# A change to a kernel

A Trainium2 kernel in raw Bass. Each change is traced through the code before it is run; then its result is given, and at the end why.

## The inputs

From the reference program:

~~~python
kernel_name = 'mk_decoder_postln_d2_seqx_r8_714a7e'
~~~

The reference program's inputs, by name, type and shape:

~~~text
x: float32 [8, 128, 256]
ctx_2048: float32 [8, 128, 256]
fside_S2_0: float32 [128]
L0_attn_w_qkv: float32 [256, 6144]
L0_attn_w_o: float32 [2048, 256]
L0_xattn_ssm_kernel: float32 [16, 256]
L0_xattn_D: float32 [16]
L0_ffn_gate: float32 [256, 32]
L0_ffn_gate_up_proj: float32 [32, 256, 192]
L0_ffn_down_proj: float32 [32, 96, 256]
L1_attn_wq: float32 [256, 256]
L1_attn_wk: float32 [64, 256]
L1_attn_wv: float32 [64, 256]
L1_attn_wo: float32 [256, 256]
L1_xattn_k: float32 [16, 256]
L1_ffn_Wg: float32 [704, 256]
L1_ffn_Wu: float32 [704, 256]
L1_ffn_Wd: float32 [256, 704]
L1_ffn_Wr: float32 [8, 256]
L1_ffn_Ag: float32 [8, 16, 256]
L1_ffn_Bg: float32 [8, 704, 16]
L1_ffn_Au: float32 [8, 16, 256]
L1_ffn_Bu: float32 [8, 704, 16]
L1_ffn_Ad: float32 [8, 16, 704]
L1_ffn_Bd: float32 [8, 256, 16]
~~~

## The kernel

This version passes the check below. Parts that the changes do not touch are left out, as marked.

~~~python
from contextlib import ExitStack
import concourse.bass as bass
from concourse import mybir
F32 = mybir.dt.float32
F32R = mybir.dt.float32r
BF16 = mybir.dt.bfloat16
U32 = mybir.dt.uint32
ALU = mybir.AluOpType
ACT = mybir.ActivationFunctionType
AX = mybir.AxisListType.X
P = 128
B, S, D = 8, 128, 256
DK = D // P
TOK = B * S
HALF = TOK // 2
# ... lines 16 to 20 left out
NQ, NKV, HD = 32, 8, 8
# ... lines 22 to 39 left out
Q_W, Q_WS, K_W, K_WS, V_W, O_W = 0, D, 2 * D, 3 * D, 4 * D, 4 * D + NKV * HD
Q_COLS = O_W + D
C_ID, C_COS, C_SIN, C_CAUSAL, C_HQ = 0, P, 2 * P, 3 * P, 4 * P
# ... lines 43 to 83 left out
def decoder_layers(nc, x_nat, x_t, ctx_t, w_attn0, wo_attn0, toep0, skip0, w_res, w_moe, w_down0, sel3, w_attn1, toep1, bias1,
                   w_ffn1, w_low, sel_low, w_bd, consts, out):
    with ExitStack() as ctx:
        def sb(name, shape, dt=F32):
            return ctx.enter_context(nc.sbuf_tensor(name, shape, dt))
        def sem(name):
            return ctx.enter_context(nc.semaphore(name))
        bank = ctx.enter_context(nc.psum_tensor("bank", [P, 8, 512], F32))
        xN = sb("xN", [P, B, D])
        rN = sb("rN", [P, B, D])
        xT = sb("xT", [P, DK, TOK])
# ... lines 95 to 98 left out
        agh = sb("agh", [P, DK, 2 * P], F32R)
        agl = sb("agl", [P, DK, 2 * P], F32R)
        bd = sb("bd", [P, D])
        ring = sb("ring", [P, 2, A_WO])
        outring = sb("outring", [P, 2, D])
        ringh = sb("ringh", [P, 2, A_WO], F32R)
        ringl = sb("ringl", [P, 2, A_WO], F32R)
# ... lines 106 to 111 stand in the diff
        ident = cst[:, C_ID:C_ID + P]
        lowraw = sb("lowraw", [P, 2, LOW])
        SF = sb("SF", [P, 2, 512])
        HB = sb("HB", [P, 2, 512])
        m1 = sb("m1", [P, B])
        r1 = sb("r1", [P, B])
# ... lines 118 to 127 left out
        hbase = [[xT[:, f // 2, (f % 2) * 512:(f % 2 + 1) * 512] for f in range(4)], [HB[:, f, :] for f in range(2)]]
        hbase[0] += [rN[:, 2 * f:2 * f + 2, :].rearrange("p a d -> p (a d)") for f in range(2)]
        hbase[1] += [lowraw[:, 0, f * 512:(f + 1) * 512] for f in range(4)]
        with ExitStack() as last_stage:
# ... lines 132 to 145 left out
            wrep = [rN[:, B // 2:B, :].rearrange("p n (c r) -> p (n c) r", r=RANK), wrep1[:]]
        with ExitStack() as first_stages:
            def sb_first(name, shape, dt=F32R):
                return first_stages.enter_context(nc.sbuf_tensor(name, shape, dt))
            sb_first("arena_start", [P, SHARED - 4 * HALF], F32)
            HTh = sb_first("HTh", [P, 2, HALF])
            HTl = sb_first("HTl", [P, 2, HALF])
# ... lines 153 to 158 left out
        cT = sb("cT", [P, DK, B, S])
        wq1 = sb("wq1", [P, DK, Q_COLS])
# ... lines 161 to 221 left out
        x_in = sem("x_in")
        xt_in = [sem("xt_in0"), sem("xt_in1")]
        first_in = [sem("first_q"), sem("first_k")]
        const_in = sem("const_in")
# ... lines 226 to 256 left out
        out0_banks = sem("out0_banks")
        sum_done = sem("sum_done")
        ln_var = sem("ln_var")
        ln_sd = sem("ln_sd")
        ln_scale = sem("ln_scale")
        ln_x0 = sem("ln_x0")
# ... lines 263 to 265 left out
        xt_act = sem("xt_act")
# ... lines 267 to 317 left out
        wo_done = sem("wo_done")
        wo_added = sem("wo_added")
# ... lines 320 to 352 left out
        dve_chain = sem("dve_chain")
# ... lines 354 to 367 left out
        def _(sp):
            def load_x(j):
                half = slice(j * HALF, (j + 1) * HALF)
                sp.dma_start(xT[:, :, half], x_t[:, half].rearrange("(k p) t -> p k t", p=P)).then_inc(xt_in[j], 16)
# ... lines 372 to 388 left out
            sp.dma_start(cst[:], consts).then_inc(const_in, 16)
            sp.dma_start(dskip[:], skip0.partition_broadcast(P)).then_inc(skip0_in, 16)
            sp.dma_start(xN[:], x_nat).then_inc(x_in, 16)
            sp.dma_start(cT[:], ctx_t.rearrange("(k p) b s -> p k b s", p=P)).then_inc(ctx_in, 16)
            sp.dma_start(wres[:], w_res).then_inc(wres_in, 16)
            sp.dma_start(wq1[:], w_attn1).then_inc(wq1_in, 16)
# ... lines 395 to 414 left out
            def load_factors(n):
                if n >= 3:
                    sp.wait_ge(h_done, 2 * n - 4)
                for e in range(n * P // INTER, (n * P + P - 1) // INTER + 1):
                    first, end = max(0, e * INTER - n * P), min(P, (e + 1) * INTER - n * P)
# ... lines 420 to 459 left out
            sp.wait_ge(ln_x0, 24)
            sp.dma_start(out[:, B // 2:B, :], xN[:, B // 2:B, :]).then_inc(out_done, 16)
            for first, end, _ in LAST_UNITS:
                sp.wait_ge(ln_x1, 20 + end)
                sp.dma_start(out[:, first:end, :], xN[:, first:end, :]).then_inc(out_done, 16)
            sp.wait_ge(out_done, 16 * (1 + len(LAST_UNITS)))
        @block.gpsimd
        def _(pool):
# ... lines 468 to 475 left out
            for part in range(3):
                pool.wait_ge(hi_first, part + 1)
                cols = slice(part * D, (part + 1) * D)
# ... lines 479 to 495 left out
            def conv_products(layer, h, slot, left, right):
                pool.wait_ge(conv_done, count(2 * (CH * layer + h - 1)))
                for m in range(DK):
                    a = left[:, m, :, bass.ds(CI * h, CI)].unsqueeze(2).broadcast_to([P, B, CI, CI])
                    c = right[:, m, :, bass.ds(CI * h, CI)].unsqueeze(3).broadcast_to([P, B, CI, CI])
                    o = pairs[layer][:, slot, m, :].rearrange("p (b j i) -> p b j i", b=B, j=CI)
                    pool.tensor_tensor(o, a, c, ALU.mult).then_inc(kv_done, 1)
            xTv = xT[:].rearrange("p k (b s) -> p k b s", b=B)
            def conv_fix(h, slot):
                pool.wait_ge(toep_in[slot], 4 * (h - slot) + 16)
                pool.wait_ge(diag_done, h + 1)
                pool.tensor_tensor(toep[:, slot, 0:P], toep[:, slot, 0:P], diag[:, slot, :], ALU.add)\
# ... lines 508 to 513 left out
            for h in range(CH):
                if h == 2:
                    pool.wait_ge(xt_act, 4)
# ... lines 517 to 521 left out
            split_moe(1, 1)
            pool.wait_ge(wq1_in, 16)
            keys = [wq1[:, k, K_W:V_W].rearrange("p (g q d) -> p g q d", q=REP, d=HD)[:, :, 0, :] for k in range(DK)]
            def compact(w):
                return w[:, K_W:K_W + P].rearrange("p (g d) -> p g d", d=HD)
            for k in range(DK):
                pool.tensor_copy(wqh[k][:, 0:2 * D], wq1[:, k, 0:2 * D])
# ... lines 529 to 534 stand in the diff
            pool.tensor_copy(identb[:], ident).then_inc(const_conv, 1)
            def routed(k):
                n, j = DOWN_ORDER[k] // 2, DOWN_ORDER[k] % 2
                pool.wait_ge(route_in[n % 3], 32 * (n // 3 + 1))
                pool.wait_ge(gu_done, DOWN_ORDER[k] + 1)
                if k >= 2:
                    pool.wait_ge(hl_done, k - 1)
                pool.tensor_tensor(HT[:, k % 2, :], H1[:, DOWN_ORDER[k] % LAG, :], factors[:, n % 3, j * HALF:(j + 1) * HALF],
                                   ALU.mult).then_inc(h_done, 1)
# ... lines 544 to 574 left out
            hq = cst[:, C_HQ:C_HQ + REP].unsqueeze(2).broadcast_to([P, REP, S])
            def rotate(g):
                r, j = g % 2, g // 2
                pool.wait_ge(rope_done, tabled("q", j, r, 1))
                b = slice(4 * j, 4 * j + 4)
                pool.tensor_tensor(TC[:, 0, r, b, :], TC[:, 0, r, b, :], TS[:, 0, r, b, :], ALU.add)\
                    .then_inc(rot_done, 1)
            def spread(b, r):
# ... lines 583 to 586 left out
                pool.tensor_tensor(ke[:, n % 4, :, :], TC[:, 1, r, b, :].unsqueeze(1).broadcast_to([P, REP, S]), hq,
                                   ALU.mult).then_inc(ke_done, 1)
            for r in range(2):
                ins = pool.tensor_tensor(choose[r].rearrange("p (m q d) -> p m q d", m=4, d=HD),
                                   ident[:, 32 * r:32 * r + 32].rearrange("p (m d) -> p m d", m=4).unsqueeze(2)
# ... lines 592 to 619 left out
            pool.wait_ge(xt_act, 16)
# ... lines 621 to 623 left out
            def scaled_products(m, j):
                batches = slice(j * B // 2, (j + 1) * B // 2)
                return pool.tensor_tensor(bx1v[:, m, batches, :], bx1[:, m, batches, :], xTv[:, m, batches, :], ALU.mult)
            def skip_products(m, j):
                sk = skr[:, m, j * CH * B // 2:(j + 1) * CH * B // 2].unsqueeze(2).broadcast_to([P, CH * B // 2, CI])
                batches = slice(j * B // 2, (j + 1) * B // 2)
# ... lines 630 to 663 left out
            for m in range(TOP1):
                pool.wait_ge(mask_evac, m + 1)
                for c in range(2 - m):
                    half = slice(c * HALF, (c + 1) * HALF)
                    for w in range(2):
                        pool.wait_ge(a_lo, 2 * c + w + 1)
                        pool.tensor_tensor(am[:, w, m, 1, half], ahl[:, w, 1, half].bitcast(F32), maskT[:, m, half],
                                           ALU.mult).then_inc(am_lo, 1)
            split_ffn1(2, 0)
            for q in range(TOP1):
                pool.wait_ge(picked, q + 1)
                pool.tensor_copy(wrep[q], (hit1, rest1)[q][:].rearrange("p b e -> p (b e)").unsqueeze(2)
                                 .broadcast_to([P, B * NE1, RANK])).then_inc(wrep_done, 1)
# ... lines 677 to 679 left out
        def _(act):
            for part, arrived in enumerate((first_in[0], first_in[1], ring_in[0])):
                act.wait_ge(arrived, 16)
                cols = slice(part * D, (part + 1) * D)
                act.activation(ringh[:, 0, cols], ring[:, 0, cols], ACT.Copy).then_inc(hi_first, 1)
            def evac_q(h, slot, j):
                first = isinstance(h, int) and h == 0
                act.wait_ge(proj_done, FIRST.index(j) + 1 if first else 6 * h + 1 + j)
# ... lines 688 to 690 left out
            def evac_v(h, slot, j):
                first = isinstance(h, int) and h == 0
                act.wait_ge(proj_done, FIRST.index(4 + j) + 1 if first else 6 * h + 5 + j)
                act.wait_ge(vc_done, count(2 * (h - 1)))
                act.activation(VT[:, slot, j * HALF:(j + 1) * HALF], bank[:, FIRST_BANKS[4 + j] if first else j, :], ACT.Copy)\
                    .then_inc(act_evac, 1)
            def exps(h, j):
                act.wait_ge(nmax_done, 2 * h + j + 1)
                act.wait_ge(el_done, count(2 * (h - 1) + j + 1))
                for b in range(4 * j, 4 * j + 4):
                    ins = act.activation(E[:, b * S:(b + 1) * S], bank[:, 2 + j, (b % 4) * S:(b % 4 + 1) * S], ACT.Exp,
                                         bias=nmax[:, b:b + 1], scale=DH ** -0.5, accum_out=rowsum[:, b:b + 1])
                ins.then_inc(exp_done, 1)
            def high_e(h, j):
                act.wait_ge(en_done, 2 * h + j + 1)
                act.wait_ge(csum_done, count(2 * (h - 1) + j + 1))
                half = slice(j * HALF, (j + 1) * HALF)
                act.activation(Eh[:, half], E[:, half], ACT.Copy).then_inc(eh_done, 1)
            def high_v(h, j):
                act.wait_ge(vc_done, 2 * h + j + 1)
                act.wait_ge(out0_done, h)
                half = slice(j * HALF, (j + 1) * HALF)
                act.activation(VTch[:, half], VTc[:, half], ACT.Copy).then_inc(vh_done, 1)
            def high_out(n, slot, used, at):
                act.wait_ge(outring_in[slot], 8 * (n - slot) + 16)
                act.wait_ge(used, at)
                act.activation(outh[:, slot, :], outring[:, slot, :], ACT.Copy).then_inc(wo_hi, 1)
# ... lines 718 to 740 left out
            act.wait_ge(const_in, 16)
            for h in range(4):
                act.activation(diag[:, h, :], ident, ACT.Identity, scale=dskip[:, h:h + 1]).then_inc(diag_done, 1)
            two_at_a_time(act, NH, head)
            def evac_keys(j, r):
                act.wait_ge(qkv_psum, made("s", j, r))
# ... lines 747 to 753 stand in the diff
                    act.activation(sd[:, half], mv[:, half, 1], ACT.Sqrt, bias=eps[:, 0:1]).then_inc(ln_sd, 1)
                deviations(lead)
                act.wait_ge(ln_scale, layer_norm + 1)
                for i in range(B // 2):
                    b = lead * B // 2 + i
                    x = bank[:, 4 + b // 2, (b % 2) * D:(b % 2 + 1) * D] if summed else rN[:, b, :]
                    act.activation(xN[:, b, :], x, ACT.Identity, bias=shift[:, i:i + 1],
                                   scale=rstd[:, b:b + 1]).then_inc(ln_x0, 1)
                deviations(1 - lead)
                if not turn:
                    return
                for n, (k, j) in enumerate(((0, 0), (1, 0), (0, 1), (1, 1))):
                    if n == 2 and layer_norm == 2:
# ... lines 767 to 774 stand in the diff
            def skip_diagonal(h):
# ... lines 776 to 782 stand in the diff
            def silu(i):
                act.wait_ge(g_done, i + 1)
                if i >= 2:
                    act.wait_ge(gu_done, i - 1)
                act.activation(SG[:, i % 2, :], bank[:, 3 * (i % 2), :], ACT.Silu).then_inc(silu_done, 1)
            def evac_router():
                act.wait_ge(rwt_psum, 1)
                act.activation(rwT[:, HALF:TOK], bank[0:NE0, 7, :], ACT.Copy).then_inc(rwt_done, 1)
            def high_half(i):
# ... lines 792 to 794 left out
                act.activation(HTh[:, i % 2, :], HT[:, i % 2, :], ACT.Copy).then_inc(hh_done, 1)
            def high_down(n):
                if n < 2:
                    high_out(NH + n, n % 2, out0_banks, 4)
# ... lines 799 to 802 left out
            act.activation(logitT, bank[:, 6, 0:2 * S], ACT.Copy).then_inc(lt_evac, 1)
# ... lines 804 to 817 left out
            norm_and_turn(2, high=True)
            def evac_pt(t):
# ... lines 820 to 822 left out
                act.activation(PT[t % 8], bank[:, 6 + t % 2, :], ACT.Copy).then_inc(turned_out, 1)
            def evac_y(n):
# ... lines 825 to 827 left out
                act.activation(SF[:, n % 2, :], bank[:, value_bank(n), :], ACT.Copy).then_inc(y_evac, 1)
            def evac_pair(q):
                act.wait_ge(y_psum, q + 1)
                if q >= 2:
                    act.wait_ge(wo_done, q - 1)
                act.activation(yT[q % 2].rearrange("p k b t -> p (k b t)"), bank[:, 5 + q // 3, :], ACT.Copy).then_inc(yt_evac, 1)
# ... lines 834 to 851 left out
            act.activation(sd[:, 0:B // 2], mv[:, 0:B // 2, 1], ACT.Sqrt, bias=eps[:, 0:1]).then_inc(ln_sd, 1)
            evac_pair(3)
            act.wait_ge(ln_scale, 4)
            for b in range(B // 2):
                act.activation(xN[:, b, :], rN[:, b, :], ACT.Identity, bias=shift[:, b:b + 1],
                               scale=rstd[:, b:b + 1]).then_inc(ln_x0, 1)
            act.wait_ge(ln_var, 8)
            act.activation(sd[:, B // 2:B], mv[:, B // 2:B, 1], ACT.Sqrt, bias=eps[:, 0:1]).then_inc(ln_sd, 1)
            for n, (k, j) in enumerate(((0, 0), (1, 0), (0, 1), (1, 1))):
                act.wait_ge(xt_psum, 12 + n + 1)
                act.activation(xT[:, k, j * HALF:(j + 1) * HALF], bank[:, 2 * k + j, :], ACT.Copy).then_inc(xt_act, 1)
# ... lines 863 to 873 left out
            def high_hidden(j):
# ... lines 875 to 877 left out
                act.activation(HSh[:, j % 4, :], HS[:, j % 4, :], ACT.Copy).then_inc(h_hi, 1)
            act.wait_ge(l1_psum, 1)
            act.activation(HS[:, 3, 0:2 * S], bank[:, 4, 2 * S:4 * S], ACT.Copy).then_inc(l1_evac, 1)
# ... lines 881 to 884 left out
            for m in range(TOP1):
                act.wait_ge(mask_psum, 2 * m + 2)
                act.activation(maskT[:, m, :], bank[:, 6 + m, :].bitcast(BF16), ACT.Copy).then_inc(mask_evac, 1)
# ... lines 888 to 894 left out
            for n in range(4):
                c, q = 1 - n // 2, n % 2
                act.wait_ge(wt_psum, n + 1)
                act.activation(WT[:, q, c * HALF:(c + 1) * HALF], bank[:, q, :], ACT.Copy).then_inc(wt_evac, 1)
            def last_deviations(n, first, end):
                act.wait_ge(ln_var, 11 + n)
                act.activation(sd[:, first:end], mv[:, first:end, 1], ACT.Sqrt, bias=eps[:, 0:1]).then_inc(ln_sd, 1)
            last_deviations(0, B // 2, B)
            act.wait_ge(ln_scale, 6)
            for b in range(B // 2, B):
                act.activation(xN[:, b, :], rN[:, b, :], ACT.Identity, bias=shift[:, b - B // 2:b - B // 2 + 1],
                               scale=rstd[:, b:b + 1]).then_inc(ln_x0, 1)
# ... lines 907 to 909 left out
        def _(dve):
            chained = [0]
            def link(ins):
                chained[0] += 1
                ins.then_inc(dve_chain, 1)
                dve.wait_ge(dve_chain, chained[0])
            for j in range(2):
                half = slice(j * HALF, (j + 1) * HALF)
                dve.wait_ge(xt_in[j], 16)
                for k in range(DK):
                    dve.tensor_copy(xTh[:, k, half], xT[:, k, half]).then_inc(x_high, 1)
# ... lines 921 to 925 left out
            dve.memset(eps[:], EPS).then_inc(eps_set, 1)
            dve.wait_ge(vn_ones, 1)
            dve.tensor_copy(ones[:], Vn[:, 0:P]).then_inc(ones_done, 1)
            def evac_k(h, slot, j):
                first = isinstance(h, int) and h == 0
                dve.wait_ge(proj_done, FIRST.index(2 + j) + 1 if first else 6 * h + 3 + j)
                dve.wait_ge(s_done, count(2 * (h - 1)))
                dve.tensor_copy(KT[:, slot, j * HALF:(j + 1) * HALF], bank[:, FIRST_BANKS[2 + j] if first else j, :]).then_inc(dve_evac, 1)
            def row_max(h, j):
# ... lines 935 to 938 left out
                dve.tensor_scalar(nmax[:, 4 * j:4 * j + 4], mx[:, 4 * j:4 * j + 4], -(DH ** -0.5), None, ALU.mult)\
                    .then_inc(nmax_done, 1)
            def recip(h, j):
                dve.wait_ge(exp_done, 2 * h + j + 1)
                dve.reciprocal(rinv[:, 4 * j:4 * j + 4], rowsum[:, 4 * j:4 * j + 4]).then_inc(rinv_done, 1)
                dve.wait_ge(rinv_done, 2 * h + j + 1)
                e = E[:, j * HALF:(j + 1) * HALF].rearrange("p (b k) -> p b k", b=4)
                dve.tensor_tensor(e, e, rinv[:, 4 * j:4 * j + 4].unsqueeze(2).broadcast_to([P, 4, S]), ALU.mult)\
                    .then_inc(en_done, 1)
            def low_e(h, j):
                dve.wait_ge(eh_done, 2 * h + j + 1)
                half = slice(j * HALF, (j + 1) * HALF)
                dve.tensor_tensor(El[:, half], E[:, half], Eh[:, half].bitcast(F32), ALU.subtract)\
                    .then_inc(el_done, 1)
            def low_v(h, j):
                dve.wait_ge(vh_done, 2 * h + j + 1)
                half = slice(j * HALF, (j + 1) * HALF)
                dve.tensor_tensor(VTcl[:, half], VTc[:, half], VTch[:, half].bitcast(F32), ALU.subtract)\
# ... lines 957 to 961 left out
            def scale_v(h, slot, j):
# ... lines 963 to 965 left out
                dve.tensor_tensor(VTc[:, j * HALF:(j + 1) * HALF], bank[:, 2 + j, :],
                                  VT[:, slot, j * HALF:(j + 1) * HALF], ALU.mult).then_inc(vc_done, 1)
# ... lines 968 to 983 left out
                    evac_k(h + 1, 1 - slot, 1)
                low_v(h, 0)
                scale_v(h, slot, 1)
                low_v(h, 1)
            evac_k(0, 0, 0)
            evac_k(0, 0, 1)
# ... lines 990 to 1019 stand in the diff
                                             bank[:, first_bank + q, :].rearrange("p (b d) -> p b d", b=2),
                                             xN[:, 2 * q:2 * q + 2, :], ALU.add)
                def statistics(j):
                    for b in range(4 * j, 4 * j + 4):
                        ins = dve.bn_stats(st[:, b, :], rN[:, b, :])
                    link(ins)
                    for b in range(4 * j, 4 * j + 4):
                        ins = dve.bn_aggr(mv[:, b, :], st[:, b, :])
                    ins.then_inc(ln_var, 1)
                def deviation_inverse(j):
                    half = slice(4 * j, 4 * j + 4)
                    dve.wait_ge(ln_sd, 2 * layer_norm + (j != lead) + 1)
                    link(dve.reciprocal(rstd[:, half], sd[:, half]))
                add(2 * lead)
                link(add(2 * lead + 1))
                statistics(lead)
                if not apart:
                    add(2 - 2 * lead)
                    link(add(3 - 2 * lead))
                deviation_inverse(lead)
                dve.scalar_tensor_tensor(shift[:], mv[:, 4 * lead:4 * lead + 4, 0], -1.0, rstd[:, 4 * lead:4 * lead + 4],
                                         ALU.mult, ALU.mult).then_inc(ln_scale, 1)
                if apart:
                    add(2 - 2 * lead)
                    link(add(3 - 2 * lead))
                statistics(1 - lead)
                deviation_inverse(1 - lead)
                for b in range(4 - 4 * lead, B - 4 * lead):
                    dve.scalar_tensor_tensor(xN[:, b, :], rN[:, b, :], mv[:, b, 0:1], rstd[:, b:b + 1].broadcast_to([P, D]),
                                             ALU.subtract, ALU.mult).then_inc(ln_x1, 1)
            def split_x(n_split, j):
                for k in range(DK):
                    dve.wait_ge(xt_high, 4 * n_split + 2 * j + k + 1)
# ... lines 1053 to 1059 stand in the diff
                    dve.wait_ge(conv_done, s + 1)
                    dve.wait_ge(osum_done, count(s - 1))
                    g = gate[:, l, :, bass.ds(CI * h, CI)].unsqueeze(2).broadcast_to([P, B, CI, CI])
                    dve.tensor_tensor(prod[:, l, :].rearrange("p (b j i) -> p b j i", b=B, j=CI),
                                      bank[:, 2 * slot + l, :].rearrange("p (b j i) -> p b j i", b=B, j=CI),
                                      g, ALU.mult).then_inc(prod_done, 1)
                for l in range(DK):
                    s = 2 * (CH * layer + h) + l
                    dve.wait_ge(prod_done, s + 1)
                    dve.tensor_reduce(oT[:, l, :, bass.ds(CI * h, CI)],
                                      prod[:, l, :].rearrange("p (b j i) -> p b j i", b=B, j=CI), AX, ALU.add)\
                        .then_inc(osum_done, 1)
            xTv = xT[:].rearrange("p k (b s) -> p k b s", b=B)
            dve.wait_ge(xt_act, 4)
# ... lines 1074 to 1076 left out
            norm_summed(1, ot_psum, [1, 2, 3, 4])
            for j in range(2):
                split_x(0, j)
            def chosen(values, n, top, mask, scratch, between=None):
                for b in range(B):
                    ins = dve.max(top8[:, b, :], values[:, b, :])
                link(ins)
# ... lines 1084 to 1087 left out
                link(ins)
                link(dve.tensor_copy(idxf[:], idx8[:]))
                iota = cst[:, C_IOTA:C_IOTA + n].unsqueeze(1).broadcast_to([P, B, n])
                for r in range(top):
# ... lines 1092 to 1095 left out
                    at = idxf[:, :, r:r + 1].broadcast_to([P, B, n])
                    link(dve.tensor_tensor(scratch if r else mask, iota, at, ALU.is_equal))
                    if r:
                        link(dve.tensor_tensor(mask, mask, scratch, ALU.add))
            dve.wait_ge(logit_done, 1)
            lg = bank[:, 4, 0:B * NE0].rearrange("p (b e) -> p b e", b=B)
            link(dve.tensor_reduce(m1[:], lg, AX, ALU.max))
            dve.tensor_tensor(e0, lg, m1[:].unsqueeze(2).broadcast_to([P, B, NE0]), ALU.subtract)\
                .then_inc(logits_shifted, 1)
            def gated(i):
# ... lines 1106 to 1109 left out
                dve.tensor_tensor(H1[:, i % LAG, :], bank[:, 1 + i % 2, :], SG[:, i % 2, :], ALU.mult).then_inc(gu_done, 1)
# ... lines 1111 to 1122 left out
            dve.tensor_tensor(rw, rw, r1[:].unsqueeze(2).broadcast_to([P, B, NE0]), ALU.mult).then_inc(rw_done, 1)
            gated(4)
            dve.wait_ge(rwt_psum, 1)
            dve.tensor_copy(rwT[:, 0:HALF], bank[0:NE0, 5, :]).then_inc(rwt_done, 1)
# ... lines 1127 to 1142 left out
            def turn_queries(j, r, t):
                dst, table = ((TC, cos), (TS, sin))[t]
                dve.wait_ge(qkv_psum, made("q", j, r, t))
                dve.tensor_tensor(dst[:, 0, r, 4 * j:4 * j + 4, :],
                                  bank[:, PRODUCT_BANKS[made("q", j, r, t) - 1], :].rearrange("p (b t) -> p b t", b=4),
                                  table, ALU.mult).then_inc(rope_done, 1)
            def turn_keys(j):
# ... lines 1150 to 1152 left out
                dve.tensor_tensor(k_turned, bank[:, PRODUCT_BANKS[made("k", j) - 1], :].rearrange("p (b t) -> p b t", b=4),
                                  k_table.unsqueeze(1).broadcast_to([P, 4, S]), ALU.mult).then_inc(rope_done, 1)
            dve.wait_ge(const_conv, 2)
            dve.tensor_copy(k_table[0:P // 2], cst[0:P // 2, C_COS:C_COS + P])
            link(dve.tensor_copy(k_table[P // 2:P], cst[P // 2:P, C_SIN:C_SIN + P]))
# ... lines 1158 to 1160 left out
            def norm_y(n):
# ... lines 1162 to 1165 left out
                dve.reciprocal(yr[:], y[:, :, :, HD]).then_inc(y_rec, 1)
                dve.wait_ge(y_rec, n + 1)
                to = yN[:, n // 2, n % 2 * P:(n % 2 + 1) * P].rearrange("p (m q d) -> p q m d", q=REP, d=HD)
                dve.tensor_tensor(to, y[:, :, :, 0:HD], yr[:].unsqueeze(3).broadcast_to([P, REP, NKV // 2, HD]), ALU.mult)\
                    .then_inc(yn_done, 1)
            causal = cst[:, C_CAUSAL:C_CAUSAL + P].unsqueeze(1).broadcast_to([P, REP, S])
            def add_pair(q):
                dve.wait_ge(wo_done, q + 1)
                dve.tensor_tensor(rN[:, 2 * q:2 * q + 2, :], bank[:, 5 + 2 * (q // 3), :].rearrange("p (b d) -> p b d", b=2),
                                  xN[:, 2 * q:2 * q + 2, :], ALU.add).then_inc(wo_added, 1)
            def scores_of(t):
                return probs[t % 12].rearrange("p (q s) -> p q s", q=REP)
            for n in range(2 * B):
                for t in range(4 * n, 4 * n + 4):
# ... lines 1180 to 1184 left out
                    dve.tensor_tensor(scores_of(t), bank[:, t % 4, :].rearrange("p (q s) -> p q s", q=REP), causal, ALU.add)\
# ... lines 1186 to 1197 left out
                for t in range(4 * n, 4 * n + 4):
                    dve.wait_ge(masked1, t + 1)
                    dve.tensor_reduce(mx1[:, t % 12, :], scores_of(t), AX, ALU.max).then_inc(max1_done, 1)
                if n >= 3:
                    norm_y(n - 3)
                if 3 <= n < 7:
# ... lines 1204 to 1209 stand in the diff
                return ins
            def aggregate(first, end):
                for b in range(first, end):
                    ins = dve.bn_aggr(mv[:, b, :], st[:, b, :])
                ins.then_inc(ln_var, 1)
            def inverse_root(first, end, at):
                dve.wait_ge(ln_sd, at)
                link(dve.reciprocal(rstd[:, first:end], sd[:, first:end]))
            dve.wait_ge(y_psum, 3)
            dve.wait_ge(wo_done, 1)
            dve.tensor_copy(yT[0].rearrange("p k b t -> p (k b t)"), bank[:, 5, :]).then_inc(yt_evac, 1)
            dve.wait_ge(wo_added, 2)
            link(statistics_of(0, B // 2))
            aggregate(0, B // 2)
            norm_y(2 * B - 3)
            norm_y(2 * B - 2)
            norm_y(2 * B - 1)
            inverse_root(0, B // 2, 7)
            dve.wait_ge(ln_x0, 12)
            dve.scalar_tensor_tensor(shift[:], mv[:, 0:B // 2, 0], -1.0, rstd[:, 0:B // 2], ALU.mult, ALU.mult).then_inc(ln_scale, 1)
# ... lines 1230 to 1242 stand in the diff
                conv_reduce(1, h, slot, cT)
            conv1(0, 0)
            conv1(1, 1)
            with dve.Fori(1, CH // 4) as i:
                conv1(2 * i, 0)
                conv1(2 * i + 1, 1)
            dve.wait_ge(bx1v_done, 1)
            for m in range(DK):
                ins = dve.tensor_reduce(skr[:, m, :], bx1v[:, m, :, :].rearrange("p b (h i) -> p (b h) i", i=CI),
                                        AX, ALU.add)
# ... lines 1253 to 1258 left out
            for m in range(DK):
                dve.tensor_tensor(oT[:, m, :, CI * (CH - 2):S], oT[:, m, :, CI * (CH - 2):S],
                                  bx1[:, m, :, CI * (CH - 2):S], ALU.add).then_inc(sum_done, 1)
            norm_summed(4, ot_psum, [5, 6, 7, 8])
            for j in range(2):
                split_x(2, j)
            def low_input(n):
                c, w = n // 2, n % 2
                dve.wait_ge(a_hi, n + 1)
                half = slice(c * HALF, (c + 1) * HALF)
                dve.scalar_tensor_tensor(ahl[:, w, 1, half], bank[:, A_BANKS[n], :], SCALING,
                                         ahl[:, w, 0, half].bitcast(F32), ALU.mult, ALU.subtract).then_inc(a_lo, 1)
            dve.wait_ge(l1_done, 1)
            lg1 = bank[:, 4, 0:B * NE0].rearrange("p (b e) -> p b e", b=B)[:, :, 0:NE1]
            link(dve.tensor_reduce(m1[:], lg1, AX, ALU.max))
            dve.tensor_tensor(we1[:], lg1, m1[:].unsqueeze(2).broadcast_to([P, B, NE1]), ALU.subtract)\
# ... lines 1275 to 1278 left out
            link(ins)
            for b in range(B):
                ins = dve.max_index(idx8[:, b, :], top8[:, b, :], we1[:, b, :])
            link(ins)
            link(dve.tensor_copy(idxf[:], idx8[:]))
            iota1 = cst[:, C_IOTA:C_IOTA + NE1].unsqueeze(1).broadcast_to([P, B, NE1])
            def expert_is(q):
                return idxf[:, :, q:q + 1].broadcast_to([P, B, NE1])
            for q in range(TOP1):
                ins = dve.tensor_tensor(pick[:, q, :, :], iota1, expert_is(q), ALU.is_equal)
            link(ins)
            dve.tensor_copy(maskrep[:, 0, :, :, :], pick[:, 0, :, :].unsqueeze(3).broadcast_to([P, B, NE1, RANK]))\
                .then_inc(mrep_done, 1)
            link(dve.tensor_tensor(pick[:, 1, :, :], pick[:, 1, :, :], pick[:, 0, :, :], ALU.subtract))
            dve.tensor_copy(maskrep[:, 1, :, :, :], pick[:, 1, :, :].unsqueeze(3).broadcast_to([P, B, NE1, RANK]))\
# ... lines 1294 to 1296 left out
            def hidden(k):
# ... lines 1298 to 1307 left out
                dve.tensor_tensor(h, bank[:, UP[c], :], SF[:, c, :], ALU.mult).then_inc(f_mul, 1)
# ... lines 1309 to 1312 left out
            def masked_high(m, c):
                dve.wait_ge(mask_psum, 2 * m + 1)
                half = slice(c * HALF, (c + 1) * HALF)
                for w in range(2):
                    dve.tensor_tensor(am[:, w, m, 0, half], ahl[:, w, 0, half].bitcast(F32),
                                      bank[:, 4 + m, :].bitcast(BF16)[:, half], ALU.mult).then_inc(am_hi, 1)
# ... lines 1319 to 1323 left out
            for w in range(2):
                dve.tensor_tensor(am[:, w, 1, 1, HALF:TOK], ahl[:, w, 1, HALF:TOK].bitcast(F32),
                                  bank[:, 5, :].bitcast(BF16)[:, HALF:TOK], ALU.mult).then_inc(am_last, 1)
# ... lines 1327 to 1345 left out
            for c in (1, 0):
                dve.wait_ge(wt_evac, 4 - 2 * c)
                half = slice(c * HALF, (c + 1) * HALF)
# ... lines 1349 to 1351 left out
                dve.tensor_tensor(HS[:, 2 * c, :], HS[:, 2 * c, :], HS[:, 2 * c + 1, :], ALU.add).then_inc(dw_done, 1)
# ... lines 1353 to 1360 left out
            dve.wait_ge(ln_x0, 20)
# ... lines 1362 to 1367 left out
            dve.wait_ge(ln_sd, 11)
            link(dve.reciprocal(rstd[:, B // 2:B], sd[:, B // 2:B]))
            dve.scalar_tensor_tensor(shift[:], mv[:, B // 2:B, 0], -1.0, rstd[:, B // 2:B], ALU.mult, ALU.mult)\
                .then_inc(ln_scale, 1)
            for n, (first, end, at) in enumerate(LAST_UNITS):
# ... lines 1373 to 1377 left out
                dve.wait_ge(ln_sd, 12 + n)
                link(dve.reciprocal(rstd[:, first:end], sd[:, first:end]))
                for b in range(first, end):
                    dve.scalar_tensor_tensor(xN[:, b, :], last_sum[b], mv[:, b, 0:1], rstd[:, b:b + 1].broadcast_to([P, D]),
                                             ALU.subtract, ALU.mult).then_inc(ln_x1, 1)
        @block.tensor
        def _(pe):
# ... lines 1385 to 1411 left out
            def key_weights(h, j):
                pe.wait_ge(el_done, 2 * h + j + 1)
                half = slice(j * HALF, (j + 1) * HALF)
                pe.matmul(bank[:, 2 + j, :], ones[:], Eh[:, half], start=True, stop=False)
                pe.matmul(bank[:, 2 + j, :], ones[:], El[:, half], start=False, stop=True).then_inc(csum_done, 1)
# ... lines 1417 to 1420 left out
            def attn_out(h, slot):
                pe.wait_ge(wo_split, h + 1)
                for b in range(B):
# ... lines 1424 to 1430 left out
                    if isinstance(h, int) and h == NH - 1 and b % 2 == 1:
                        ins.then_inc(out0_banks, 1)
# ... lines 1433 to 1469 left out
            def project_first(c):
# ... lines 1471 to 1473 left out
                for k in range(DK):
                    pe.wait_ge(x_high, 2 * j + k + 1)
                    wc = slice(part * D + k * P, part * D + (k + 1) * P)
# ... lines 1477 to 1481 left out
                for k in range(DK):
                    wc = slice(part * D + k * P, part * D + (k + 1) * P)
                    pe.matmul(o, ringl[:, 0, wc], xTh[:, k, halves[j]], start=False, stop=False)
                for k in range(DK):
                    pe.wait_ge(x_low, 2 * j + k + 1)
                    wc = slice(part * D + k * P, part * D + (k + 1) * P)
                    ins = pe.matmul(o, ringh[:, 0, wc], xTl[:, k, halves[j]], start=False, stop=(k == DK - 1))
                ins.then_inc(proj_done, 1)
            for c in FIRST:
# ... lines 1491 to 1508 stand in the diff
                        if j == 0:
                            pe.wait_ge(done, steps[l])
                        for b in range(4 * j, 4 * j + 4):
                            ins = pe.matmul(bank[:, 4 + b // 2, (b % 2) * D + l * P:(b % 2) * D + (l + 1) * P],
                                            oT[:, l, b, :], ident, start=False, stop=(b % 2 == 1 and l == DK - 1),
                                            skip_group_check=True)
                            if b % 2 == 1 and l == DK - 1:
                                ins.then_inc(ot_psum, 1)
            def begin_with_x(q):
                pe.matmul(bank[:, 4 + q, :], ident, xN[:, 2 * q:2 * q + 2, :].rearrange("p b d -> p (b d)"),
                          start=True, stop=False, skip_group_check=True)
# ... lines 1520 to 1525 left out
            pe.wait_ge(xt_act, 4)
# ... lines 1527 to 1532 left out
            turn(1)
            pe.wait_ge(wres_in, 16)
            def logits():
                pe.wait_ge(xt_act, 8)
                for k in range(DK):
                    for g in range(4):
                        ins = pe.matmul(bank[32 * g:32 * (g + 1), 6, 0:2 * S], wres[:, k, R_GATE:R_GATE + NE0],
                                        xT[:, k, 2 * g * S:2 * (g + 1) * S], start=(k == 0), stop=(k == DK - 1))
                ins.then_inc(lt_psum, 1)
            def turn_logits():
                pe.wait_ge(lt_evac, 1)
                to = bank[:, 4, 0:B * NE0].rearrange("p (g i e) -> p i g e", g=4, i=2)
                for i in range(2):
                    ins = pe.transpose(to[:, i, :, :], logitT[:, i * S:(i + 1) * S], ident)
                ins.then_inc(logit_done, 1)
            def turn_router():
                pe.wait_ge(rw_done, 1)
                for b in range(B):
                    ins = pe.transpose(bank[0:NE0, 5 + 2 * (b // 4), (b % 4) * S:(b % 4 + 1) * S], rw[:, b, :], ident)
# ... lines 1552 to 1653 left out
            turn(2, range(B // 2, B))
            pe.wait_ge(xt_act, 12)
# ... lines 1656 to 1658 left out
            def turn_probs(t):
# ... lines 1660 to 1666 left out
                for q in range(REP):
                    ins = pe.transpose(bank[:, 6 + t % 2, q * S:(q + 1) * S], probs[t % 12][:, q * S:(q + 1) * S], ident)
# ... lines 1669 to 1682 left out
            def turn_y(n):
# ... lines 1684 to 1688 left out
                for q in range(REP):
                    ins = pe.transpose(bank[:, turned_bank(n), q * S:(q + 1) * S], SF[:, n % 2, q * S:(q + 1) * S], ident)
                ins.then_inc(y_turned, 1)
            def turn_pair(q):
# ... lines 1693 to 1695 left out
                if 1 <= q < 3:
                    pe.wait_ge(wo_added, q)
                for k in range(DK):
                    for b in (2 * q, 2 * q + 1):
                        at = (2 * k + b % 2) * S
                        ins = pe.transpose(bank[:, 5 + q // 3, at:at + S], yN[:, b, k * P:(k + 1) * P], ident)
                ins.then_inc(y_psum, 1)
            def project_out(b):
                q = b // 2
# ... lines 1705 to 1711 stand in the diff
            project_queries(0, 1, 0)
            project_queries(0, 1, 1)
            values(0, B // 2)
            scores1(1)
            values(B // 2, B)
            for n in range(1, 2 * B):
# ... lines 1718 to 1742 left out
            turn_y(last - 2)
            turn_probs(4 * last + 1)
            turn_probs(4 * last + 2)
            turn_probs(4 * last + 3)
            weigh(last - 1)
            weigh(last)
            turn_y(last - 1)
# ... lines 1750 to 1755 stand in the diff
            begin_with_x(0)
            begin_with_x(1)
            pe.wait_ge(xt_act, 16)
            conv_layer(1)
            begin_with_x(2)
            begin_with_x(3)
            pe.wait_ge(skip_add, 2)
            turn_back(sum_done, (1, 2))
            turn(4)
            def logits1(j):
                pe.wait_ge(xt_act, 18 + 2 * j)
                for k in range(DK):
                    for g in range(4):
                        ins = pe.matmul(bank[32 * g:32 * (g + 1), 4, (2 + j) * S:(3 + j) * S], wres[:, k, R_WR:R_WR + NE0],
                                        xT[:, k, (4 * j + g) * S:(4 * j + g + 1) * S], start=(j == 0 and k == 0),
                                        stop=(k == DK - 1), skip_group_check=True)
                return ins
            def turn_logits1():
                pe.wait_ge(l1_evac, 1)
                for j in range(2):
                    ins = pe.transpose(bank[:, 4, j * S:(j + 1) * S], HS[:, 3, j * S:(j + 1) * S], ident)
                ins.then_inc(l1_done, 1)
            def rank_inputs(n):
                c, w = n // 2, n % 2
                o, cols = bank[:, A_BANKS[n], :], slice(w * P, (w + 1) * P)
# ... lines 1781 to 1788 left out
            def turn_masks(m):
                pe.wait_ge(mrep_done, m + 1)
                for at in (4 + m, 6 + m):
# ... lines 1792 to 1796 left out
                    for b in range(B):
                        ins = pe.transpose(to[:, b * S:(b + 1) * S], maskrep[:, m, b, :, :].rearrange("p e r -> p (e r)"),
                                           identb[:])
                    ins.then_inc(mask_psum, 1)
            def with_ranks(o, f, w, m, c):
                half = halves[c]
# ... lines 1803 to 1805 left out
                pe.matmul(o, blh[:, f, w, :], am[:, w, m, 0, half], start=False, stop=False, skip_group_check=True)
                pe.matmul(o, bll[:, f, w, :], am[:, w, m, 0, half], start=False, stop=False, skip_group_check=True)
# ... lines 1808 to 1837 left out
            def down_ranks(j):
# ... lines 1839 to 1844 left out
                pe.matmul(o, ringh[:, f % 2, cols], HSl[:, j % 4, :], start=False, stop=(f == FB - 1),
                          skip_group_check=True).then_inc(f_adp, 1)
# ... lines 1847 to 1982 left out
~~~

## The check

Each version is built for the chip and then run in the instruction-level simulator with its race detector on. The run must end, and the outputs must be finite and agree with the reference within bounds. A version can fail by a data race, a semaphore race, a deadlock, NaN or inf, wrong values, a read of memory that it has not written, or a refusal by the build. The simulator fills memory that was never written with NaN and refuses most reads of bytes that still belong to an earlier tile. The race detector takes semaphore waits and drains, with what follows from them, as order. Queue order serves between TensorE's matmuls and transposes, except in the row-tile case below; on another engine it does not order a compute instruction's write after an earlier compute instruction's read, whatever the distance. It also counts as data races, when nothing orders them, two engines on one PSUM bank and 32-partition quadrant, reads included; two matmuls from different row tiles of one tiling mode into one bank and quadrant; and two Pool instructions in which different Q7 cores both read or both write the same 16 partitions, the cores being counted from each operand's start partition. A wait on an engine's compute instruction covers its earlier compute instructions. Most reads of SBUF or PSUM bytes last written under another tensor's name are refused, padding included.

## Change 1, to the kernel above

~~~diff
--- before.py
+++ after.py
@@ -106,6 +106,7 @@
         st = sb("st", [P, B, 6])
         mv = sb("mv", [P, B, 2])
         eps = sb("eps", [P, 1])
+        root = sb("root", [P, 1])
         sd = sb("sd", [P, B])
         rstd = sb("rstd", [P, B])
         shift = sb("shift", [P, B // 2])
@@ -529,6 +530,7 @@
                 ins = pool.tensor_copy(compact(wqh[k]), keys[k])
             ins.then_inc(wq_hi, 1)
             pool.wait_ge(wq_hi, 1)
+            pool.wait_ge(ln_scale, 2)
             for k in range(DK):
                 pool.tensor_tensor(wql[k][:, 0:2 * D], wq1[:, k, 0:2 * D], wqh[k][:, 0:2 * D].bitcast(F32), ALU.subtract)
                 pool.tensor_tensor(compact(wql[k]), keys[k], compact(wqh[k]).bitcast(F32), ALU.subtract).then_inc(wq_split, 1)
@@ -747,7 +749,7 @@
                 act.activation(TC[:, 1, r, 4 * j:4 * j + 4, :],
                                bank[:, PRODUCT_BANKS[made("s", j, r) - 1], :].rearrange("p (b t) -> p b t", b=4), ACT.Copy)\
                     .then_inc(act_evac, 1)
-            def norm_and_turn(layer_norm, turn=True, high=False, lead=0, first_bank=0, summed=False):
+            def norm_and_turn(layer_norm, turn=True, high=False, lead=0, summed=False):
                 def deviations(j):
                     half = slice(j * B // 2, (j + 1) * B // 2)
                     act.wait_ge(ln_var, 2 * layer_norm + (j != lead) + 1)
@@ -767,8 +769,8 @@
                         evac_keys(0, 0)
                         evac_keys(0, 1)
                     act.wait_ge(xt_psum, 4 * layer_norm + n + 1)
-                    act.activation(xT[:, k, j * HALF:(j + 1) * HALF], bank[:, first_bank + 2 * k + j, :], ACT.Copy)\
-                        .then_inc(xt_act, 1)
+                    act.activation(xT[:, k, j * HALF:(j + 1) * HALF], bank[:, 6 - 2 * j + k if layer_norm == 0 else 2 * k + j, :],
+                                   ACT.Copy).then_inc(xt_act, 1)
                     if high:
                         act.activation(xTh[:, k, j * HALF:(j + 1) * HALF], bank[:, 2 * k + j, :], ACT.Copy)\
                             .then_inc(xt_high, 1)
@@ -776,7 +778,8 @@
                 act.wait_ge(toep_fix, h - 3)
                 act.activation(diag[:, h % 4, :], ident, ACT.Identity, scale=dskip[:, h:h + 1]).then_inc(diag_done, 1)
             act.wait_ge(eps_set, 1)
-            norm_and_turn(0, first_bank=4)
+            act.activation(root[:], eps[:], ACT.Sqrt)
+            norm_and_turn(0, summed=True)
             for h in range(4, CH):
                 skip_diagonal(h)
             norm_and_turn(1, high=True, summed=True)
@@ -990,30 +993,48 @@
             two_at_a_time(dve, NH, head)
             def summed(b):
                 return bank[:, 4 + b // 2, (b % 2) * D:(b % 2 + 1) * D]
-            def norm_summed(layer_norm, produced, steps):
-                dve.wait_ge(ln_x0, 4 * layer_norm)
-                for j in range(2):
-                    half = slice(4 * j, 4 * j + 4)
-                    dve.wait_ge(produced, steps[2 * j + 1])
-                    for b in range(4 * j, 4 * j + 4):
-                        ins = dve.bn_stats(st[:, b, :], summed(b))
-                    link(ins)
+            def norm_summed(layer_norm, produced, steps, half_summed=False):
+                def add(q):
+                    dve.wait_ge(produced, steps[q])
+                    return dve.tensor_tensor(rN[:, 2 * q:2 * q + 2, :],
+                                             bank[:, 4 + q, :].rearrange("p (b d) -> p b d", b=2),
+                                             xN[:, 2 * q:2 * q + 2, :], ALU.add)
+                def sums(b):
+                    return rN[:, b, :] if half_summed and b >= 4 else summed(b)
+                def statistics(first, end):
+                    for b in range(first, end):
+                        ins = dve.bn_stats(st[:, b, :], sums(b))
+                    return ins
+                def aggregate_half(j):
                     for b in range(4 * j, 4 * j + 4):
                         ins = dve.bn_aggr(mv[:, b, :], st[:, b, :])
                     ins.then_inc(ln_var, 1)
-                    dve.wait_ge(ln_sd, 2 * layer_norm + j + 1)
-                    link(dve.reciprocal(rstd[:, half], sd[:, half]))
-                    if j == 0:
-                        dve.scalar_tensor_tensor(shift[:], mv[:, half, 0], -1.0, rstd[:, half], ALU.mult, ALU.mult)\
-                            .then_inc(ln_scale, 1)
+                if layer_norm == 0:
+                    dve.wait_ge(x_in, 16)
+                else:
+                    dve.wait_ge(ln_x0, 4 * layer_norm)
+                dve.wait_ge(produced, steps[1])
+                link(statistics(0, 4))
+                aggregate_half(0)
+                if half_summed:
+                    add(2)
+                    link(add(3))
+                else:
+                    dve.wait_ge(produced, steps[3])
+                    statistics(4, 5)
+                dve.wait_ge(ln_sd, 2 * layer_norm + 1)
+                link(dve.reciprocal(rstd[:, 0:4], sd[:, 0:4]))
+                dve.scalar_tensor_tensor(shift[:], mv[:, 0:4, 0], -1.0, rstd[:, 0:4], ALU.mult, ALU.mult)\
+                    .then_inc(ln_scale, 1)
+                link(statistics(4 if half_summed else 5, B))
+                aggregate_half(1)
+                dve.wait_ge(ln_sd, 2 * layer_norm + 2)
+                link(dve.reciprocal(rstd[:, 4:B], sd[:, 4:B]))
                 for b in range(4, B):
-                    dve.scalar_tensor_tensor(xN[:, b, :], summed(b), mv[:, b, 0:1], rstd[:, b:b + 1].broadcast_to([P, D]),
+                    dve.scalar_tensor_tensor(xN[:, b, :], sums(b), mv[:, b, 0:1], rstd[:, b:b + 1].broadcast_to([P, D]),
                                              ALU.subtract, ALU.mult).then_inc(ln_x1, 1)
             def norm(layer_norm, produced, steps, first_bank=4, lead=0, apart=False):
-                if layer_norm == 0:
-                    dve.wait_ge(x_in, 16)
-                if layer_norm > 0:
-                    dve.wait_ge(ln_x0, 4 * layer_norm)
+                dve.wait_ge(ln_x0, 4 * layer_norm)
                 def add(q):
                     dve.wait_ge(produced, steps[q])
                     return dve.tensor_tensor(rN[:, 2 * q:2 * q + 2, :],
@@ -1053,7 +1074,7 @@
                     half = slice(j * HALF, (j + 1) * HALF)
                     dve.tensor_tensor(xTl[:, k, half], xT[:, k, half], xTh[:, k, half].bitcast(F32), ALU.subtract)\
                         .then_inc(xt_hl, 1)
-            norm(0, out0_banks, [1, 2, 3, 4])
+            norm_summed(0, out0_banks, [1, 2, 3, 4], half_summed=True)
             def conv_reduce(layer, h, slot, gate):
                 for l in range(DK):
                     s = 2 * (CH * layer + h) + l
@@ -1204,6 +1225,8 @@
                     turn_queries(1, (n - 3) // 2, (n - 3) % 2)
                 if n in (10, 14):
                     add_pair((n - 10) // 4)
+            def last_pair(b):
+                return bank[:, 7, (b % 2) * D:(b % 2 + 1) * D]
             def statistics_of(first, end):
                 for b in range(first, end):
                     ins = dve.bn_stats(st[:, b, :], rN[:, b, :])
@@ -1230,13 +1253,15 @@
             add_pair(2)
             dve.wait_ge(wo_added, 3)
             statistics_of(B // 2, B - 2)
-            add_pair(3)
-            dve.wait_ge(wo_added, 4)
-            link(statistics_of(B - 2, B))
+            dve.wait_ge(wo_done, 4)
+            for b in range(B - 2, B):
+                ins = dve.bn_stats(st[:, b, :], last_pair(b))
+            link(ins)
             aggregate(B // 2, B)
             inverse_root(B // 2, B, 8)
             for b in range(B // 2, B):
-                dve.scalar_tensor_tensor(xN[:, b, :], rN[:, b, :], mv[:, b, 0:1], rstd[:, b:b + 1].broadcast_to([P, D]),
+                x = rN[:, b, :] if b < B - 2 else last_pair(b)
+                dve.scalar_tensor_tensor(xN[:, b, :], x, mv[:, b, 0:1], rstd[:, b:b + 1].broadcast_to([P, D]),
                                          ALU.subtract, ALU.mult).then_inc(ln_x1, 1)
             dve.wait_ge(xt_act, 16)
             def conv1(h, slot):
@@ -1491,18 +1516,28 @@
                 project_first(c)
             pe.wait_ge(ones_done, 1)
             two_at_a_time(pe, NH, head)
+            def add_x(q):
+                pe.matmul(bank[:, 4 + q, :], ident, xN[:, 2 * q:2 * q + 2, :].rearrange("p b d -> p (b d)"),
+                          start=False, stop=False, skip_group_check=True)
+            pe.wait_ge(const_in, 16)
+            pe.wait_ge(x_in, 16)
+            add_x(0)
+            add_x(1)
             attn_out(NH - 1, 1)
             conv(0, 1, 1)
-            def turn(layer_norm, batches=range(B), first_bank=0):
+            def turned_place(layer_norm, k, j):
+                if layer_norm == 0:
+                    return bank[:, 6 - 2 * j + k, :]
+                return bank[:, 2 * k + j, :]
+            def turn(layer_norm, batches=range(B)):
                 for b in batches:
                     pe.wait_ge(ln_x1 if b >= 4 else ln_x0, 4 * layer_norm + b % 4 + 1)
                     for k in range(DK):
-                        ins = pe.transpose(bank[:, first_bank + 2 * k + b // 4, (b % 4) * S:(b % 4 + 1) * S],
+                        ins = pe.transpose(turned_place(layer_norm, k, b // 4)[:, (b % 4) * S:(b % 4 + 1) * S],
                                            xN[:, b, k * P:(k + 1) * P], ident)
                         if b % 4 == 3:
                             ins.then_inc(xt_psum, 1)
-            pe.wait_ge(const_in, 16)
-            turn(0, first_bank=4)
+            turn(0)
             def turn_back(done, steps):
                 for j in range(2):
                     for l in range(DK):
@@ -1705,7 +1740,8 @@
                 pe.wait_ge(yt_evac, q + 1)
                 for k in range(DK):
                     ins = pe.matmul(bank[:, 5 + 2 * (q // 3), (b % 2) * D:(b % 2 + 1) * D], yT[q % 2][:, k, b % 2, :],
-                                    wq1[:, k, O_W:O_W + D], start=(k == 0), stop=(k == DK - 1))
+                                    wq1[:, k, O_W:O_W + D], start=(q < 3 and k == 0), stop=(k == DK - 1),
+                                    skip_group_check=True)
                 if b % 2 == 1:
                     ins.then_inc(wo_done, 1)
             scores1(0)
@@ -1750,6 +1786,8 @@
             turn_y(last)
             project_out(5)
             turn_pair(3)
+            pe.matmul(bank[:, 7, :], ident, xN[:, 6:8, :].rearrange("p b d -> p (b d)"), start=True, stop=False,
+                      skip_group_check=True)
             project_out(6)
             project_out(7)
             turn(3)
~~~

### Trace

1. The diff, hunk by hunk.
 - `root` is a new [P,1] SBUF tensor.
 - Pool gains `wait_ge(ln_scale, 2)` before the `wql` subtractions.
 - `norm_and_turn` drops `first_bank`. Its layer-0 source bank becomes `6 - 2*j + k`.
 - ACT writes `root` with a Sqrt of `eps`, and layer 0 runs with `summed=True`.
 - DVE `norm_summed` is rewritten with `half_summed`. `norm` loses its layer-0 branch, and layer 0 calls `norm_summed`.
 - DVE layer 3 takes batches 6 and 7 from bank 7 through `last_pair`, and `add_pair(3)` goes.
 - PE gains `add_x(0)` and `add_x(1)` into banks 4 and 5, with earlier `const_in`/`x_in` waits. `turn(0)` uses new places.
 - `project_out` gets `start=(q < 3 and k == 0)`, and PE gains an identity matmul into bank 7.

2. `root`: four bytes per partition are asked for, so growth is small. ACT runs `act.wait_ge(eps_set, 1)` and then reads `eps`, which DVE's memset has written. Nothing printed reads `root`; its only write is finite. This closes.

3. Can Pool's `ln_scale >= 2` stall forever? DVE increments it once per norm: 1 for layer 0, 2 for layer 1. Layer 1 needs convolution layer 0, whose Pool work (`for h in range(CH)`) stands above `split_moe(1, 1)` and this wait. The Pool lines held back include `wql`, `identb` and later routing. `const_conv` is waited on by DVE only at `k_table`, long after norm 1. No printed wait closes a cycle.

4. Early PE waits: can `x_in` or `const_in` depend on the last head? ACT waits for `const_in` before `two_at_a_time(act, NH, head)`, so `cst` must arrive before the heads run. On SP the `dskip` and `xN` DMAs follow `cst` immediately, with no wait between them. Both waits are met.

5. `add_x(q)`: output `bank[:, 4+q, :]` is 512 fp32, one bank; lhsT is `ident` and rhs is two batches of `xN`. With `start=False` it must find the bits set and the sum live. It follows `two_at_a_time(pe, NH, head)` and precedes `attn_out(NH-1, 1)`, so the earlier heads have written these banks. The attention start flags are in omitted lines 1424 to 1430, but the passing code accumulates all heads there. The Trainium skill states that a matmul without `first_mm` adds where the bit is set, so banks 4 and 5 end as attention plus x. PE issues in order, and each operand uses the full 128 rows.

6. DVE layer 0, traced. It waits `x_in` 16, then `out0_banks` 2 (b=1 and b=3 of the last head). `statistics(0,4)` reads banks 4 and 5 while PE may write 6 and 7, which are different banks. The link makes `st` visible, and `ln_var` becomes 1. `add(2)` waits 3 and reads bank 6; `add(3)` waits 4 and reads bank 7; both write `rN[4:8]`. The link covers both. Then `ln_sd >= 1`, `rstd[0:4]`, `shift`, and `ln_scale` = 1. `statistics(4, 8)` uses `rN`, and `ln_var` becomes 2. `ln_sd >= 2` follows ACT's wait on `ln_var` 2, so `mv[4:8]` is complete when the `xN` writes read it.

7. Is `xN` overwritten while PE still reads it? ACT's write of `xN[0:4]` follows `ln_scale` 1, which follows `out0_banks` 2, an increment on a PE instruction after `add_x`. A wait on a compute instruction covers that engine's earlier compute instructions. DVE's writes to `xN[4:8]` come after the linked adds that read them. Ordered.

8. Bank traffic in `turn(0)`. For b=0..3, j=0, transposes go to banks 6 and 7. PE has waited `ln_x0` 1, which follows `ln_scale`, which follows the linked `add(3)`; DVE is finished with both banks. Meanwhile ACT reads banks 4 and 5 for batches 1 to 3, so there is no shared bank. For b=4..7 the targets are 4 and 5. By b=3 PE has waited `ln_x0` 4, so ACT's last read of bank 5 is done, and DVE's statistics ended before `ln_var` 1.

9. Evacuation: ACT takes (k,j) = (0,0),(1,0),(0,1),(1,1), so banks 6,7,4,5. `xt_psum` rises at b=3 for k=0 and k=1, then at b=7. The values 1 to 4 match the banks in that order. The later `begin_with_x` calls of layer 0 are partly omitted; the printed `wait_ge(xt_act, 4)` covers all four evacuations for what follows it.

10. Layers 1 and 4 through the new `norm_summed`: `ln_x0` 4 (or 16) protects `shift` and `rstd`. After half 0, it waits `steps[3]` and reads bank 6 for b=4. Does that extra wait block ACT? `turn_back` yields all four increments after its `done` waits at j=0, without needing this norm. `st[4]` is unlinked at first, but `link(statistics(5, B))` waits on a later DVE instruction and covers it. ACT's reads of banks 4 and 5 run beside DVE reads of 6 and 7 only.

11. Bank 7 in layer 3: is it free when the identity matmul issues? The last `turn_probs` there is t=4*last+3, evacuated by ACT into `PT`, which `weigh(last)` must have before it. `turn_pair(3)` transposes `yN` of batches 6 and 7, so it needs the final `norm_y`; any reading of turned values has ended. Its own output and ACT's `evac_pair(3)` use bank 6. The wait lines are omitted, but these data dependences must already hold in the passing kernel. `add_pair(2)` reads bank 5.

12. Accumulation there: start=True with xN[6:8] sets the whole bank. `project_out(6)` fills columns 0 to 255 and `project_out(7)` 256 to 511, all with start False, so neither clears the other. For q<3 the flags are as before. `wo_done` 4 comes with b=7.

13. Readers of bank 7: DVE waits `wo_done` 4, takes `bn_stats`, links, then writes `xN` straight from PSUM with one PSUM tensor input, which is legal. PE's next write to bank 7 is `begin_with_x(3)`, after `turn(3)` waited for all `ln_x1`. PE's read of xN[6:8] precedes `wo_done` 4, hence the DVE overwrite.

14. Removed increment: `wo_added` now ends at 3. The printed waits ask for 1, 2 or 3: `turn_pair` q=1,2, and DVE 2 and 3. A hidden wait for 4 cannot be seen. The residual sum is no longer written to `rN[:, 6:8]` in layer 3; the only printed layer-3 readers of that sum were the replaced lines.

15. The riskiest new access is `turn(0)` writing banks 6 and 7 just after DVE's adds, closed by `link(add(3))` before `ln_scale`. Next is the bank-7 seed, closed by what `turn_pair(3)` must already await. No fault is established, so the forecast is that the version passes.

Verdict before the run: it passes the check (chance of passing: 83 in 100).

### Result

The version passed the check.

## Why change 1 passed

A near version failed with a data race:

~~~text
PsumBankConflict: PSUM bank conflict (core 0): PE WRITE(bank) and the earlier DVE READ(bank) both use PSUM bank 7, partitions 0-31, and nothing orders them: the earlier instruction is DVE instruction #295 and engine PE is only synchronized with DVE instructions through #294.
Prior Instruction I-2985 : DVE TensorTensor wait:S[out0_banks]>=4 out=[dt.float32@rN_set+1536:[[2048, 128], [1, 512]]] in=[dt.float32@bank_set+3584:[[4096, 128], [1, 512]], dt.float32@xN_set+1536:[[2048, 128], [1, 512]]] op=AluOpType.add  update:S[dve_chain]++1
[cut]
~~~

From that version to this one:

~~~diff
--- before.py
+++ after.py
@@ -1019,4 +1019,5 @@
                 if half_summed:
                     add(2)
+                    link(add(3))
                 else:
                     dve.wait_ge(produced, steps[3])
@@ -1026,6 +1027,4 @@
                 dve.scalar_tensor_tensor(shift[:], mv[:, 0:4, 0], -1.0, rstd[:, 0:4], ALU.mult, ALU.mult)\
                     .then_inc(ln_scale, 1)
-                if half_summed:
-                    link(add(3))
                 link(statistics(4 if half_summed else 5, B))
                 aggregate_half(1)
~~~

The tightest place is `turn(0)`, which now transposes batches 0 to 3 into banks 6 and 7 (`6 - 2 * j + k`) right after DVE's residual adds read them. Inside `turn(0)`, PE's only wait before those transposes is `ln_x0`, from ACT, which waited for `ln_scale` 1. So each DVE read of banks 6 and 7 must precede the `ln_scale` increment.

Here `add(2)` and `link(add(3))` stand before that `scalar_tensor_tensor`. The link waits on `dve_chain`, and a wait on an engine's compute instruction covers its earlier compute instructions, so both reads are done first.

The near version issued `link(add(3))` just after the instruction that increments `ln_scale`. Its message names that add: a DVE TensorTensor waiting `out0_banks` >= 4 and reading `bank_set+3584`, which is bank 7, as instruction #295, with PE synchronized only through #294. Instruction #294 is likely the `ln_scale` producer.

The deciding rule comes from the stated check and the message: two engines on one PSUM bank and 32-partition quadrant must be ordered, reads included. The Trainium skill gives the same hazard for the chip, as `PSUM_COLLISION`.

The trace in hindsight. Step 8 decided it, and step 15 named the same line as the riskiest place; the near version's message confirms the DVE read of bank 7 and a PE write; the PE instruction itself is in the cut part, so that it is a `turn(0)` transpose is read from the code. Step 5 rested on left-out attention flags, and step 11 on left-out `turn_probs` and `turn_pair` waits, inferred from data dependences. Step 14 left a hidden wait for `wo_added` 4 open; the completed run settles that doubt, since nothing stalled. The pass also settles, in the simulator, the bank-7 seed and the `add_x` accumulation. The chip itself was not run.

To carry over. When transposes are moved into PSUM banks that another engine has just read, check that each such read comes before the increment that reaches the writer, directly or through a third engine.
